# A change to a kernel

A Trainium2 kernel in raw Bass. Each change is traced through the code before it is run; then its result is given, and at the end why.

## The inputs

From the reference program:

~~~python
kernel_name = 'mk_hybrid_d1_jaxref_r8_27d63e'
~~~

The reference program's inputs, by name, type and shape:

~~~text
L0_attn_a_x: float32 [1, 2048, 128]
L0_attn_a_qkv_w: float32 [384, 128]
L0_attn_a_qkv_b: float32 [384]
L0_attn_a_proj_w: float32 [128, 128]
L0_attn_a_proj_b: float32 [128]
L0_attn_b_w_qkv: float32 [384, 128]
L0_attn_b_w_proj: float32 [128, 128]
L0_attn_b_b_proj: float32 [128]
L0_ffn_W_r: float32 [128, 128]
L0_ffn_W_k: float32 [128, 128]
L0_ffn_W_v: float32 [128, 128]
L0_ffn_mu_r: float32 [128]
L0_ffn_mu_k: float32 [128]
~~~

## The kernel

This version passes the check below. Parts that the changes do not touch are left out, as marked.

~~~python
from contextlib import ExitStack
import concourse.bass as bass
from concourse import mybir
ALU = mybir.AluOpType
ACT = mybir.ActivationFunctionType
AX = mybir.AxisListType
F32 = mybir.dt.float32
BF16 = mybir.dt.bfloat16
P = 128
N = 2048
C = 128
H = 16
D = C // H
NT = N // P
CHUNKS = 4
TPC = NT // CHUNKS
CW = N // CHUNKS
QUADS = 4
HQ = H // QUADS
UNITS = CHUNKS * QUADS
STEPS = NT
LN_EPS = 1e-5
Z_EPS = 2.0 ** -23
SCALE = float(D) ** -0.5
SL = 64
S_MAX = 32
S_C = 40
SCORE_BANKS = 3
PROBS = 8
LEAD = STEPS + 3
SUMS_STEP = 2
ATT_STEP = 4
PROJ_STEP = 6
QUERY_STEPS = (8, 10)
STACK_STEP = 14
B_PAIR = 0
B_RING = 4
B_OUT = 7
B_XT = 2
B_K, B_Q, B_V = 4, 5, 6
W_COLS = {}
for _name, _n in (("qkv", 3 * C), ("qkv_b", 3 * C), ("proj", C), ("proj_b", C), ("lin_qkv", 3 * C), ("lin_proj", C),
                  ("lin_proj_b", C), ("r", C), ("k", C), ("v", C), ("mu", 2)):
    W_COLS[_name] = (sum(n for _, n in W_COLS.values()), _n)
W_TOTAL = sum(n for _, n in W_COLS.values())
W_FIRST = 6 * C
K_COS, K_SIN, K_IDENT, K_BLOCK, K_TOTAL = 0, 64, 128, 256, 384
def ring_places(first, last):
    places, at = {}, 0
    for n in range(first, last + 1):
        for kt in range(STEPS):
            before, after = [], []
            if kt == ATT_STEP and n % QUADS == 0 and n > 0:
                before = [("att", n, t) for t in range(TPC)]
            if kt in QUERY_STEPS and n + 2 < UNITS:
                before = [("queries", n + 2, QUERY_STEPS.index(kt))]
            if kt == STACK_STEP and n + 1 < UNITS:
                before, after = [("stack", n + 1, 0)], [("stack", n + 1, 1)]
            for key in before + [("scores", n, kt, h) for h in range(HQ)] + after:
                places[key] = at
                at += 1
    return places, at
def build(nc, x_in, w_in, k_in, out):
    ctx = ExitStack()
    with ctx:
        def sb(name, shape, dt):
            return ctx.enter_context(nc.sbuf_tensor(name, shape, dt))
        def sem(name):
            return ctx.enter_context(nc.semaphore(name))
        ps = ctx.enter_context(nc.psum_tensor("ps", [P, 8, 512], F32))
# ... lines 71 to 89 left out
        kn_raw = sb("kn_raw", [P, NT * H * SL // 2], F32)
# ... lines 91 to 97 left out
        probs = kn_raw[:, 0:PROBS * 512].rearrange("p (b n) -> p b n", b=PROBS)
        at = PROBS * 512
        ot = kn_raw[:, at:at + 2 * 512].rearrange("p (b n) -> p b n", b=2)
        at += 2 * 512
        attn = kn_raw[:, at:at + CW].rearrange("p (t c) -> p t c", t=TPC)
        at += CW
        attT = kn_raw[:, at:at + 512]
        def wcol(name, a=0, b=None):
            at, n = W_COLS[name]
            return w[:, at + a:at + (n if b is None else b)]
        ident = kc[:, K_IDENT:K_IDENT + P]
        cos = kc[:, K_COS:K_COS + 64].rearrange("p (t i) -> p t i", t=NT)
        sin = kc[:, K_SIN:K_SIN + 64].rearrange("p (t i) -> p t i", t=NT)
        block_mask = kc[:, K_BLOCK:K_BLOCK + P]
# ... lines 112 to 153 left out
        chain = sem("dve_chain")
        pair_s = sem("pair_ready")
        pair_used = sem("pair_used")
        max_s = sem("max_ready")
        ring_s = sem("ring_ready")
        ring_used = sem("ring_used")
        pv_s = sem("sums_step_done")
        ot_s = sem("sums_stored")
        on_s = sem("sums_turned")
        attn_s = sem("attn_ready")
        proj_s = sem("proj_ready")
        x1_s = sem("x1_ready")
        mix_s = sem("mixed_weights_ready")
        r_s, kk_s, v_s = sem("r_ready"), sem("k_ready"), sem("v_ready")
        sg_s, kr_s, ks_s = sem("sigmoid_ready"), sem("relu_ready"), sem("square_ready")
        xf_s = sem("ffn_added")
        q3_s, kv3_s = sem("lin_q_ready"), sem("lin_kv_ready")
# ... lines 171 to 183 left out
        tail_items, _ = ring_places(3 * QUADS + 1, UNITS - 1)
# ... lines 185 to 189 left out
        class Part:
            def __init__(self, first, last, items, start, c=0, per_c=0):
                self.first, self.last, self.items, self.start, self.c, self.per = first, last, items, start, c, per_c
            def unit(self, n, times=1, plus=0):
                if self.per:
                    return self.c * (QUADS * times) + (n * times + plus)
                return n * times + plus
            def ring(self, key, plus=1):
                v = self.start + self.items[key] + plus
                return self.c * self.per + v if self.per else v
            def bank(self, key):
                return B_RING + (self.start + self.items[key]) % SCORE_BANKS
            def a_step(self, n, kt):
                s = n * STEPS + kt + LEAD
                if not self.per and s >= UNITS * STEPS:
                    return None
                return s // STEPS, s % STEPS
            def more(self, n, k):
                return bool(self.per) or n + k < UNITS
            def chunk_tile(self, n, t):
                if self.per:
                    return self.c * TPC + (TPC * (n // QUADS) + t)
                return TPC * (n // QUADS) + t
        def attention(eng, step):
            for n in range(0, 1):
                for kt in range(STEPS):
                    step(Part(0, 0, head_items, RING0), n, kt)
            with eng.Fori(0, CHUNKS - 1) as c:
                part = Part(1, QUADS, body_items, RING0 + head_n, c, body_n)
                for n in range(1, QUADS + 1):
                    for kt in range(STEPS):
                        step(part, n, kt)
            start = RING0 + head_n + (CHUNKS - 1) * body_n
            part = Part(3 * QUADS + 1, UNITS - 1, tail_items, start)
            for n in range(3 * QUADS + 1, UNITS):
                for kt in range(STEPS):
                    step(part, n, kt)
            return part
        def before():
            return Part(0, 0, {key: i for i, key in enumerate(start_keys)}, 0)
        @block.sync
# ... lines 231 to 244 left out
        def _(pool):
            links = [0]
            def link(ins):
                links[0] += 1
                ins.then_inc(pool_chain, 1)
                pool.wait_ge(pool_chain, links[0])
            def pads(raw):
                words = raw[:, :].rearrange("p (g s) -> p g s", s=SL // 2)
                pool.memset(words[:, :, S_MAX // 2:S_C // 2], 0.0)
                return pool.memset(words[:, :, (S_C + 16) // 2:], 0.0)
            def root(q):
                pool.wait_ge(stats_s, q + 1)
                if q >= 1:
                    pool.wait_ge(rstd_s, q)
                link(pool.tensor_scalar(ve[:, :], mv[:, q % CHUNKS, :, 1], LN_EPS, None, ALU.add))
                pool.tensor_tensor(rstd[:, q % CHUNKS, :], ve[:, :], neghalf[:, :], ALU.pow).then_inc(rstd_s, 1)
# ... lines 261 to 268 left out
            def stack_q(i):
# ... lines 270 to 286 left out
                if i == 0:
                    ins.then_inc(q_turned, 1)
                    return
                link(ins)
# ... lines 291 to 307 left out
            for i in range(CHUNKS):
                pool.wait_ge(qv_taken, 2 * i + 2)
                v = vt[:, i * TPC:(i + 1) * TPC, :, 0:D]
                bias = wcol("qkv_b", 2 * C, 3 * C).rearrange("p (h d) -> p h d", h=H).unsqueeze(1)
                pool.tensor_tensor(v, v, bias.broadcast_to([P, TPC, H, D]), ALU.add).then_inc(values_s, 1)
            for i in range(1, CHUNKS):
                pool.wait_ge(q_split, i)
# ... lines 315 to 317 left out
            pb = wcol("proj_b").unsqueeze(1).broadcast_to([P, NT, C])
            pool.tensor_tensor(x[:, :, :], x[:, :, :], pb, ALU.add).then_inc(xb_s, 1)
            for q in range(CHUNKS, 4 * CHUNKS):
                root(q)
        @block.scalar
        def _(act):
            def store_ht(q, dst, bank=B_OUT):
                act.wait_ge(xt_s, q + 1)
                act.activation(dst, ps[:, bank, :], ACT.Copy).then_inc(ht_s, 1)
            def store_qv(i):
                act.wait_ge(qv_mm, 2 * i + 1)
                act.activation(qraw[:, i], ps[:, B_Q, :].rearrange("p (t c) -> p t c", t=TPC),
                               ACT.Copy).then_inc(qv_taken, 1)
                act.wait_ge(qv_mm, 2 * i + 2)
                act.activation(vt[:, i * TPC:(i + 1) * TPC, :, 0:D],
                               ps[:, B_V, :].rearrange("p (t h d) -> p t h d", t=TPC, h=H), ACT.Copy).then_inc(qv_taken, 1)
            def repeats(i):
                act.wait_ge(split_s, i + 1)
                t = slice(i * TPC, (i + 1) * TPC)
                k = kn[:, t, :, :]
                for to, of in ((16, 0), (24, 8), (S_C + 8, 0)):
                    last = act.activation(k[:, :, :, to:to + D], k[:, :, :, of:of + D], ACT.Copy)
                last.then_inc(dups_s, 1)
            def keys_of(bank, g, i):
                src = ps[:, bank, :].bitcast(BF16).rearrange("p (a n) -> p a n", a=2)
                return act.activation(kb[:, 2 * g:2 * g + 2, i * CW:(i + 1) * CW], src, ACT.Copy)
            def first_keys(i):
                act.wait_ge(kt_s, i + 1)
                keys_of(B_OUT, 0, i).then_inc(kt_used, 1)
            def first_queries():
                act.wait_ge(q0t_s, 1)
                act.wait_ge(pads_s, 2)
                src = ps[:, B_PAIR, :].bitcast(BF16).rearrange("p (a n) -> p a n", a=2)
                for odd in range(2):
                    rows = slice(SL * odd, SL * odd + SL)
                    last = act.activation(qa[rows, 0, odd:HQ:2, :], src[rows], ACT.Copy)
                last.then_inc(q0_s, 1)
            def first_ht(i):
                store_ht(i, ht0[:, 1 + i * CW:1 + (i + 1) * CW], B_XT + i % 2)
# ... lines 357 to 372 left out
            first_keys(3)
            def store_queries(part, n, a):
                act.wait_ge(ring_s, part.ring(("queries", n, a)))
                src = ps[:, part.bank(("queries", n, a)), 0:CW // 2].bitcast(BF16)
                for odd in range(2):
                    rows = slice(SL * odd, SL * odd + SL)
                    last = act.activation(qa[rows, n % 2, 2 * a + odd, :], src[rows, :], ACT.Copy)
                last.then_inc(ring_used, 1)
            def store_stack(part, n, a):
                act.wait_ge(ring_s, part.ring(("stack", n, a)))
                src = ps[:, part.bank(("stack", n, a)), 0:CW // 2].bitcast(BF16)
                act.activation(qb[:, n % 2, a, :], src, ACT.Copy).then_inc(ring_used, 1)
            def store_sums(part, n):
                act.wait_ge(pv_s, part.unit(n, STEPS, STEPS))
                act.activation(ot[:, n % 2, :], ps[:, B_OUT, :], ACT.Copy).then_inc(ot_s, 1)
            def step(part, n, kt):
                if ("att", n, 0) in part.items and kt == ATT_STEP:
                    for t in range(TPC):
                        act.wait_ge(ring_s, part.ring(("att", n, t)))
                        act.activation(attT[:, t * P:(t + 1) * P], ps[:, part.bank(("att", n, t)), 0:P],
                                       ACT.Copy).then_inc(ring_used, 1)
                if kt in QUERY_STEPS and part.more(n, 2):
                    store_queries(part, n + 2, QUERY_STEPS.index(kt))
                if kt == STACK_STEP and part.more(n, 1):
                    store_stack(part, n + 1, 0)
                for h in range(HQ):
                    key = ("scores", n, kt, h)
                    act.wait_ge(ring_s, part.ring(key))
                    j = (n * STEPS + kt) * HQ + h
                    if h == 0 and n * STEPS + kt >= PROBS // HQ:
                        act.wait_ge(pv_s, part.unit(n, STEPS, kt - PROBS // HQ + 1))
                    act.activation(probs[:, j % PROBS, :], ps[:, part.bank(key), :], ACT.Exp,
                                   scale=SCALE).then_inc(ring_used, 1)
                if kt == 0 and n >= 1:
                    store_sums(part, n - 1)
                if kt == STACK_STEP and part.more(n, 1):
                    store_stack(part, n + 1, 1)
            start = before()
            act.wait_ge(pads_s, 3)
            for key in start_keys:
                if key[0] == "keys":
                    act.wait_ge(ring_s, start.ring(key))
                    keys_of(start.bank(key), *key[1:]).then_inc(ring_used, 1)
                elif key[0] == "queries":
                    store_queries(start, *key[1:])
                else:
                    store_stack(start, *key[1:])
            end = attention(act, step)
            store_sums(end, UNITS - 1)
            act.wait_ge(on_s, UNITS + 1)
            act.activation(attT, ps[:, B_RING, :], ACT.Copy).then_inc(ot_s, 1)
            def ffn(s, i):
                q = CHUNKS * s + i
                act.wait_ge(r_s, q + 1)
                if q >= 2:
                    act.wait_ge(xf_s, q - 1)
                act.activation(sg[:, i % 2, :], ps[:, 0 + 3 * (i % 2), :], ACT.Sigmoid).then_inc(sg_s, 1)
                act.wait_ge(kk_s, q + 1)
                if q >= 1:
                    act.wait_ge(ks_s, q)
                act.activation(kr, ps[:, 1 + 3 * (i % 2), :], ACT.Relu).then_inc(kr_s, 1)
                act.wait_ge(kr_s, q + 1)
                if q >= 2:
                    act.wait_ge(v_s, q - 1)
                act.activation(ks[:, i % 2, :], kr, ACT.Square).then_inc(ks_s, 1)
            def ht_tail(stage, i):
                dst = ht1 if stage % 2 == 0 else ht0
                store_ht(CHUNKS * (stage + 1) + i, dst[:, 1 + i * CW:1 + (i + 1) * CW])
# ... lines 441 to 445 left out
            for i in range(CHUNKS + 1):
                if i < CHUNKS:
                    ht_tail(1, i)
                if i >= 1:
                    j = i - 1
                    act.wait_ge(q3_s, j + 1)
                    act.activation(qt[:, j * CW:(j + 1) * CW], ps[:, 0, :], ACT.Relu).then_inc(q3a_s, 1)
                    act.wait_ge(kv3_s, j + 1)
                    if j >= 2:
                        act.wait_ge(ctx_s, j - 1)
                    kv = ps[:, 1:3, :].rearrange("p b (t c) -> p (b t) c", t=2)
                    act.activation(kn3[:, j % 2, :, :], kv[:, :, 0:C], ACT.Relu)
                    act.activation(vn3[:, j % 2, :, 0:C], kv[:, :, C:2 * C], ACT.Copy).then_inc(kv3a_s, 1)
            for i in range(CHUNKS):
                act.wait_ge(lt_s, i + 1)
                act.activation(att3[:, i % 2, :], ps[:, 4 + i % 2, :], ACT.Copy).then_inc(lta_s, 1)
                if i >= 1:
                    ht_tail(2, i - 1)
# ... lines 464 to 467 left out
        def _(pe):
            pe.wait_ge(k_s, 16)
            pe.wait_ge(identb_s, 1)
            def turn_xn(q, bank=B_OUT, free=None):
                pe.wait_ge(xn_s, q + 1)
                free = q if free is None else free
                if free > 0:
                    pe.wait_ge(ht_s, free)
                for t in range(TPC):
                    last = pe.transpose(ps[:, bank, t * P:(t + 1) * P], xn[:, q % 2, t, :], ident)
                last.then_inc(xt_s, 1)
            def qkv(i):
# ... lines 480 to 482 left out
                for bank, m, free, ready in ((B_K, 1, k_taken, k_mm), (B_Q, 0, qv_taken, qv_mm),
                                             (B_V, 2, qv_taken, qv_mm)):
                    if i >= 1:
                        pe.wait_ge(free, i if free is k_taken else 2 * i - 1 + (m == 2))
                    for t in range(TPC):
                        tile = i * TPC + t
                        last = pe.matmul(ps[:, bank, t * C:(t + 1) * C], ht0[:, 1 + tile * P:1 + (tile + 1) * P],
                                         wcol("qkv", m * C, (m + 1) * C), start=True, stop=True)
                    last.then_inc(ready, 1)
            def turn_keys(bank, g, i):
                dst = ps[:, bank, :].bitcast(BF16)
                for a in range(2):
                    for t in range(TPC):
                        src = kn_rows[:, i * TPC + t, 2 * SL * (2 * g + a):2 * SL * (2 * g + a + 1)]
                        at = a * CW + t * P
                        last = pe.transpose(dst[:, at:at + P], src, identb[:, :])
                return last
            def first_keys(i):
                pe.wait_ge(dups_s, i + 1)
                if i == 0:
                    pe.wait_ge(pads_s, 1)
                else:
                    pe.wait_ge(kt_used, i)
                turn_keys(B_OUT, 0, i).then_inc(kt_s, 1)
            def first_queries():
                pe.wait_ge(q_split, 1)
                dst = ps[:, B_PAIR, :].bitcast(BF16)
                for a in range(2):
                    for t in range(TPC):
                        at = a * CW + t * P
                        last = pe.transpose(dst[:, at:at + P], qn_rows[:, t, 2 * SL * a:2 * SL * (a + 1)], identb[:, :])
                last.then_inc(q0t_s, 1)
            def first_turn(i):
                turn_xn(i, B_XT + i % 2, i - 1)
# ... lines 517 to 527 left out
            first_keys(2)
            def turn_q(part, key):
                _, n, a = key
                free = part.ring(key, 1 - SCORE_BANKS)
                if not isinstance(free, int) or free > 0:
                    pe.wait_ge(ring_used, free)
                if key[0] == "queries":
                    pe.wait_ge(q_split, part.c + (n // QUADS + 1))
                pe.sem_inc(turns_begun, 1)
                dst = ps[:, part.bank(key), :].bitcast(BF16)
                h = SL * (HQ * (n % QUADS) + 2 * a)
                for t in range(TPC):
                    rows = qn_rows[:, bass.ds(part.chunk_tile(n, t), 1), :].rearrange("p a s -> p (a s)")
                    last = pe.transpose(dst[:, t * P:(t + 1) * P], rows[:, h:h + 2 * SL], identb[:, :])
                last.then_inc(ring_s, 1)
            def max_scores(part, n, s, pr):
                j, t = divmod(s, TPC)
                if not (isinstance(part.unit(n), int) and n == 0 and s == 0):
                    pe.wait_ge(pair_used, part.unit(n, 2 * STEPS, 2 * s - 1 + pr))
                for a in range(2):
                    last = pe.matmul(ps[:, B_PAIR + 2 * pr + a, :], qa[:, n % 2, 2 * pr + a, t * P:(t + 1) * P],
                                     kb[:, 2 * (n % QUADS) + pr, j * CW:(j + 1) * CW], start=True, stop=True)
                last.then_inc(pair_s, 1)
            def sums(part, n, kt):
                g = n % QUADS
                if kt == 0 and n >= 1:
                    pe.wait_ge(ot_s, part.unit(n, 1, 0))
                pe.wait_ge(ring_used, part.ring(("scores", n, kt, HQ - 1)))
                for h in range(HQ):
                    j = (n * STEPS + kt) * HQ + h
                    last = pe.matmul(ps[32 * h:32 * h + 32, B_OUT, :], vt[:, kt, HQ * g + h, :],
                                     probs[:, j % PROBS, :], start=(kt == 0), stop=(kt == STEPS - 1))
                last.then_inc(pv_s, 1)
            def turn_sums(part, n, pairs):
                pe.wait_ge(ot_s, part.unit(n, 1, 1))
                pe.wait_ge(pair_used, pairs)
                for t in range(TPC):
                    last = pe.transpose(ps[:, B_PAIR, t * P:(t + 1) * P], ot[:, n % 2, t * P:(t + 1) * P], ident)
                last.then_inc(on_s, 1)
            def step(part, n, kt):
                a = part.a_step(n, kt)
                def maximum(pr):
                    if a is None:
                        return
                    if pr == 0:
                        if kt == SUMS_STEP + 1 and n >= 1:
                            pe.wait_ge(attn_s, part.unit(n, 1, 0))
                        if kt == PROJ_STEP + 1 and n >= 1 and n % QUADS == 0:
                            pe.wait_ge(x1_s, part.unit(n, 1, 0) // QUADS)
                        if a[1] == 0:
                            key = ("queries", a[0], 1)
                            pe.wait_ge(ring_used, part.ring(key) if key in part.items else before().ring(key))
                    max_scores(part, *a, pr)
                def scores(heads):
                    for h in heads:
                        key = ("scores", n, kt, h)
                        pe.wait_ge(ring_used, part.ring(key, 1 - SCORE_BANKS))
                        rows = slice(SL * (h % 2), SL * (h % 2) + SL)
                        pe.matmul(ps[:, part.bank(key), :], kb[rows, 2 * (n % QUADS) + h // 2, kt * P:(kt + 1) * P],
                                  qb[rows, n % 2, h // 2, :], start=True, stop=True).then_inc(ring_s, 1)
                late = kt in (SUMS_STEP + 1, PROJ_STEP + 1)
                if not late:
                    maximum(0)
                if kt == ATT_STEP and n >= 1 and n % QUADS == 0:
                    turn_attn(part, n)
                if kt in QUERY_STEPS and part.more(n, 2):
                    turn_q(part, ("queries", n + 2, QUERY_STEPS.index(kt)))
                if kt == STACK_STEP and part.more(n, 1):
                    pe.wait_ge(max_s, part.unit(n, 1, 2))
                    turn_q(part, ("stack", n + 1, 0))
                scores((0, 1))
                maximum(0 if late else 1)
                scores((2, 3))
                if kt >= 1:
                    sums(part, n, kt - 1)
                elif n > part.first:
                    sums(part, n - 1, STEPS - 1)
                elif n >= 1:
                    carried_sums(part, n)
                if late:
                    maximum(1)
                if kt == SUMS_STEP and n >= 1:
                    turn_sums(part, n - 1, part.unit(n, 2 * STEPS, 2 * (kt + LEAD) + 1) if a else 2 * UNITS * STEPS)
                if kt == PROJ_STEP and n >= 1 and n % QUADS == 0:
                    project(part, n)
                if kt == STACK_STEP and part.more(n, 1):
                    turn_q(part, ("stack", n + 1, 1))
            def carried_sums(part, n):
                g = (n - 1) % QUADS
                pe.wait_ge(ring_used, part.ring(("scores", n, 0, 0), 0))
                for h in range(HQ):
                    j = ((n - 1) * STEPS + STEPS - 1) * HQ + h
                    last = pe.matmul(ps[32 * h:32 * h + 32, B_OUT, :], vt[:, STEPS - 1, HQ * g + h, :],
                                     probs[:, j % PROBS, :], start=False, stop=True)
                last.then_inc(pv_s, 1)
            def turn_attn(part, n):
                pe.wait_ge(attn_s, part.unit(n, 1, 0))
                for t in range(TPC):
                    pe.wait_ge(ring_used, part.ring(("att", n, t), 1 - SCORE_BANKS))
                    pe.transpose(ps[:, part.bank(("att", n, t)), 0:P], attn[:, t, :], ident).then_inc(ring_s, 1)
            def project(part, n):
                pe.wait_ge(ring_used, part.ring(("att", n, TPC - 1)))
                pe.wait_ge(pair_used, part.unit(n, 2 * STEPS, 2 * (PROJ_STEP + LEAD) + 1))
                for t in range(TPC):
                    last = pe.matmul(ps[:, B_PAIR, t * P:(t + 1) * P], attT[:, t * P:(t + 1) * P], wcol("proj"),
                                     start=True, stop=True)
                last.then_inc(proj_s, 1)
            start = before()
            items = iter(start_keys)
            def turn_next():
                key = next(items)
                if key[0] != "keys":
                    turn_q(start, key)
                    return
                free = start.ring(key, 1 - SCORE_BANKS)
                if free > 0:
                    pe.wait_ge(ring_used, free)
                turn_keys(start.bank(key), *key[1:]).then_inc(ring_s, 1)
            pe.wait_ge(q0_s, 1)
            pe.wait_ge(ht_s, CHUNKS)
            for s in range(LEAD):
                if s < STEPS and s % TPC == 0:
                    pe.wait_ge(kt_used, s // TPC + 1)
                if s == STEPS:
                    pe.wait_ge(ring_used, start.ring(("queries", 1, 1)))
                for pr in range(2):
                    max_scores(start, s // STEPS, s % STEPS, pr)
# ... lines 655 to 660 left out
                elif s == LEAD - 2:
                    pe.wait_ge(max_s, 1)
                    for a in range(2):
                        turn_next()
            pe.wait_ge(values_s, CHUNKS)
            pe.wait_ge(w2_s, 16)
            pe.wait_ge(ring_used, RING0)
            end = attention(pe, step)
            sums(end, UNITS - 1, STEPS - 1)
            pe.wait_ge(attn_s, UNITS - 1)
            turn_sums(end, UNITS - 1, 2 * UNITS * STEPS)
            pe.wait_ge(attn_s, UNITS)
            for t in range(TPC):
                last = pe.transpose(ps[:, B_RING, t * P:(t + 1) * P], attn[:, t, :], ident)
            last.then_inc(on_s, 1)
            pe.wait_ge(ot_s, UNITS + 1)
            for t in range(TPC):
                last = pe.matmul(ps[:, B_PAIR, t * P:(t + 1) * P], attT[:, t * P:(t + 1) * P], wcol("proj"),
                                 start=True, stop=True)
            last.then_inc(proj_s, 1)
            def natural(bank, groups, width=P):
                for t in range(TPC):
                    for m, (z, at, wt) in enumerate(groups):
                        last = pe.matmul(ps[:, bank, t * width:(t + 1) * width], z[:, at + t * P:at + (t + 1) * P],
                                         wt, start=(m == 0), stop=(m == len(groups) - 1))
                return last
            def ffn_rk(s, ht, i):
                q = CHUNKS * s + i
                b = 3 * (i % 2)
                pe.wait_ge(ht_s, CHUNKS * (1 + 2 * s) + i + 1)
                if q >= 2:
                    pe.wait_ge(ks_s, q - 1)
                natural(b, ((ht, 1 + i * CW, wmix[:, 0, :]), (ht, i * CW, wmix[:, 1, :]))).then_inc(r_s, 1)
                pe.matmul(ps[:, b + 1, :], wmix[:, 2, :], ht[:, 1 + i * CW:1 + (i + 1) * CW], start=True, stop=False)
                pe.matmul(ps[:, b + 1, :], wmix[:, 3, :], ht[:, i * CW:(i + 1) * CW], start=False,
                          stop=True).then_inc(kk_s, 1)
            def ffn_v(s, i):
                q = CHUNKS * s + i
                pe.wait_ge(ks_s, q + 1)
                if q >= 2:
                    pe.wait_ge(xf_s, q - 1)
                natural(2 + 3 * (i % 2), ((ks[:, i % 2, :], 0, wcol("v")),)).then_inc(v_s, 1)
            pe.wait_ge(mix_s, 1)
            pe.wait_ge(x1_s, CHUNKS)
            for i in range(CHUNKS + 2):
                if i < CHUNKS:
# ... lines 707 to 712 left out
            for i in range(CHUNKS + 2):
                if i < CHUNKS:
                    turn_xn(2 * CHUNKS + i)
                if 1 <= i <= CHUNKS:
# ... lines 717 to 720 left out
                    pe.matmul(ps[:, 0, :], wcol("lin_qkv", 0, C), ht0[:, 1 + j * CW:1 + (j + 1) * CW],
                              start=True, stop=True).then_inc(q3_s, 1)
                    for t in range(TPC):
                        last = pe.matmul(ps[:, 1 + t // 2, (t % 2) * 2 * C:(t % 2 + 1) * 2 * C],
# ... lines 725 to 735 left out
            def lin_out(i):
                if i >= 1:
                    pe.wait_ge(ln_s, i)
                for t in range(TPC):
                    last = pe.matmul(ps[:, t // 2, (t % 2) * 256:(t % 2) * 256 + C + H],
                                     qt[:, i * CW + t * P:i * CW + (t + 1) * P], ctxm, start=True, stop=True)
                last.then_inc(lo_s, 1)
            def lin_turn(i):
                pe.wait_ge(ln_s, i + 1)
                if i >= 2:
                    pe.wait_ge(lta_s, i - 1)
                for t in range(TPC):
                    last = pe.transpose(ps[:, 4 + i % 2, t * P:(t + 1) * P], at3[:, i % 2, t, :], ident)
                last.then_inc(lt_s, 1)
            def lin_proj(i):
                pe.wait_ge(lta_s, i + 1)
                if i >= 1:
                    pe.wait_ge(lx_s, i)
                natural(6, ((att3[:, i % 2, :], 0, wcol("lin_proj")),)).then_inc(lp_s, 1)
            pe.wait_ge(q3a_s, CHUNKS)
            lin_out(0)
# ... lines 757 to 770 left out
        def _(dve):
            links = [0]
            def link(ins):
                links[0] += 1
                ins.then_inc(chain, 1)
                dve.wait_ge(chain, links[0])
            dve.wait_ge(k_s, 16)
            dve.tensor_copy(identb[:, :], ident).then_inc(identb_s, 1)
            def ln_stats(q, i):
                if q >= 1:
                    dve.wait_ge(stats_s, q)
                if q >= CHUNKS:
                    dve.wait_ge(xn_s, q - CHUNKS + 1)
                for t in range(TPC):
                    ins = dve.bn_stats(stats[:, t, :], x[:, i * TPC + t, :])
                link(ins)
                for t in range(TPC):
                    ins = dve.bn_aggr(mv[:, q % CHUNKS, t, :], stats[:, t, :])
                ins.then_inc(stats_s, 1)
            def ln_apply(q, i):
                dve.wait_ge(rstd_s, q + 1)
                dve.wait_ge(stats_s, q + 1)
                if q >= 2:
                    dve.wait_ge(xt_s, q - 1)
                for t in range(TPC):
                    ins = dve.tensor_scalar(xn[:, q % 2, t, :], x[:, i * TPC + t, :], mv[:, q % CHUNKS, t, 0:1],
                                            rstd[:, q % CHUNKS, t:t + 1], ALU.subtract, ALU.mult)
                ins.then_inc(xn_s, 1)
            def stack_k(i):
                dve.wait_ge(k_mm, i + 1)
# ... lines 801 to 805 left out
                dve.tensor_tensor(kraw, ps[:, B_K, :].rearrange("p (t c) -> p t c", t=TPC), bias,
                                  ALU.add).then_inc(k_taken, 1)
                dve.wait_ge(k_taken, i + 1)
                v = kraw.rearrange("p t (g j two) -> p t g j two", g=H, two=2)
# ... lines 810 to 828 left out
            def take_x(i):
                dve.wait_ge(x_in_s[i], 16)
                ln_stats(i, i)
# ... lines 832 to 858 left out
            def take_max(part, n, s):
                j, t = divmod(s, TPC)
                for pr in range(2):
                    dve.wait_ge(pair_s, part.unit(n, 2 * STEPS, 2 * s + pr + 1))
                    dve.tensor_reduce(mpart[:, n % 2, t, 2 * pr:2 * pr + 2, j],
                                      ps[:, B_PAIR + 2 * pr:B_PAIR + 2 * pr + 2, :],
                                      AX.X, ALU.max).then_inc(pair_used, 1)
            LINKS_PER_UNIT = 3
            def put_max(part, n):
                g = n % QUADS
                before_ = part.unit(n, LINKS_PER_UNIT, links[0] - (1 if n else 0))
                dve.wait_ge(pair_used, part.unit(n, 2 * STEPS, 2 * STEPS))
                dve.tensor_reduce(negm[:, :, :], mpart[:, n % 2], AX.X, ALU.max, negate=True).then_inc(chain, 1)
                dve.wait_ge(chain, before_ + 1)
                tiles = bass.ds(part.chunk_tile(n, 0), TPC)
                slot = qn[:, tiles, HQ * g:HQ * g + HQ, S_MAX]
                dve.tensor_copy(slot, negm[:, :, :]).then_inc(chain, 1)
                dve.wait_ge(chain, before_ + 2)
                dve.tensor_tensor(qn[:, tiles, HQ * g:HQ * g + HQ, S_MAX + 1], negm[:, :, :], slot,
                                  ALU.subtract).then_inc(max_s, 1)
            def scale_sums(part, n):
                g = n % QUADS
                dve.wait_ge(on_s, part.unit(n, 1, 1))
                v = ps[:, B_PAIR, :].rearrange("p (t h s) -> p t h s", t=TPC, h=HQ)
                dve.reciprocal(rsum[:, :, :], v[:, :, :, D]).then_inc(chain, 1)
                ahead = min(n + 2, UNITS) if not part.per else None
                if ahead is not None:
                    dve.wait_ge(chain, links[0] + 2 * ahead + n + 1)
                else:
                    dve.wait_ge(chain, part.unit(n, LINKS_PER_UNIT, links[0] + 5))
                out_ = attn[:, :, 32 * g:32 * g + 32].rearrange(
                    "p t (h d) -> p t h d", h=HQ)
                dve.tensor_tensor(out_, v[:, :, :, 0:D], rsum[:, :, :].unsqueeze(3).broadcast_to([P, TPC, HQ, D]),
                                  ALU.mult).then_inc(attn_s, 1)
            def add_proj(part, n):
                dve.wait_ge(proj_s, part.unit(n, 1, 0) // QUADS if part.per else n // QUADS)
                dve.wait_ge(xb_s, 1)
                tiles = x[:, bass.ds(part.chunk_tile(n, -TPC), TPC), :]
                dve.tensor_tensor(tiles, tiles, ps[:, B_PAIR, :].rearrange("p (t c) -> p t c", t=TPC),
                                  ALU.add).then_inc(x1_s, 1)
            def step(part, n, kt):
                a = part.a_step(n, kt)
                if a is not None:
                    take_max(part, *a)
                    if a[1] == STEPS - 1:
                        put_max(part, a[0])
                if kt == SUMS_STEP and n >= 1:
                    scale_sums(part, n - 1)
                if kt == PROJ_STEP and n >= 1 and n % QUADS == 0:
                    add_proj(part, n)
            start = before()
            for s in range(LEAD):
                take_max(start, s // STEPS, s % STEPS)
                if s % STEPS == STEPS - 1:
                    put_max(start, s // STEPS)
            end = attention(dve, step)
            scale_sums(end, UNITS - 1)
            links[0] += 3 * UNITS
            dve.wait_ge(proj_s, CHUNKS)
            tiles = x[:, NT - TPC:NT, :]
            dve.tensor_tensor(tiles, tiles, ps[:, B_PAIR, :].rearrange("p (t c) -> p t c", t=TPC),
                              ALU.add).then_inc(x1_s, 1)
            dve.wait_ge(x1_s, CHUNKS)
            link(dve.tensor_scalar(onem, wcol("mu"), -1.0, 1.0, ALU.mult, ALU.add))
            for m, name in enumerate(("r", "k")):
                dve.tensor_scalar(wmix[:, 2 * m, :], wcol(name), wcol("mu", m, m + 1), None, ALU.mult)
                dve.tensor_scalar(wmix[:, 2 * m + 1, :], wcol(name), onem[:, m:m + 1], None, ALU.mult)
            dve.memset(ht1[:, 0:1], 0.0)
            dve.memset(vn3[:, :, :, C:C + 1], 1.0)
            dve.memset(ht0[:, 0:1], 0.0).then_inc(mix_s, 1)
            def ffn_add(s, i):
                q = CHUNKS * s + i
                t = slice(i * TPC, (i + 1) * TPC)
                dve.wait_ge(sg_s, q + 1)
                dve.wait_ge(v_s, q + 1)
                link(dve.tensor_tensor(vs, ps[:, 2 + 3 * (i % 2), :], sg[:, i % 2, :], ALU.mult))
                dve.tensor_tensor(x[:, t, :], x[:, t, :], vs.rearrange("p (t c) -> p t c", t=TPC),
                                  ALU.add).then_inc(xf_s, 1)
                dve.wait_ge(xf_s, q + 1)
            ln_stats(CHUNKS, 0)
# ... lines 939 to 956 left out
            def lin_scale(i):
                dve.wait_ge(lo_s, i + 1)
                if i >= 2:
                    dve.wait_ge(lt_s, i - 1)
                v = ps[:, 0:2, :].rearrange("p b (t c) -> p (b t) c", t=2)
                link(dve.tensor_scalar(zz[:, 0], v[:, :, C:C + H], Z_EPS, None, ALU.add))
                link(dve.reciprocal(zz[:, 1], zz[:, 0]))
                dve.tensor_tensor(at3[:, i % 2].rearrange("p t (h d) -> p t h d", h=H),
                                  v[:, :, 0:C].rearrange("p t (h d) -> p t h d", h=H),
                                  zz[:, 1].unsqueeze(3).broadcast_to([P, TPC, H, D]), ALU.mult).then_inc(ln_s, 1)
            def lin_add(i):
                t = slice(i * TPC, (i + 1) * TPC)
                dve.wait_ge(lp_s, i + 1)
                dve.tensor_tensor(x[:, t, :], x[:, t, :], ps[:, 6, :].rearrange("p (t c) -> p t c", t=TPC),
                                  ALU.add).then_inc(lx_s, 1)
                dve.wait_ge(lx_s, i + 1)
                ln_stats(3 * CHUNKS + i, i)
# ... lines 974 to 981 left out
def rope_tables():
    import numpy as np
    inv = (np.float32(1.0) / np.float32(10000.0) ** (np.arange(0, D, 2, dtype=np.float32) / np.float32(D))).astype(np.float32)
    freqs = (np.arange(N, dtype=np.float32)[:, None] * inv[None, :]).astype(np.float32)
    def lay(z):
        return z.astype(np.float32).reshape(NT, P, D // 2).transpose(1, 0, 2).reshape(P, NT * D // 2)
    return lay(np.cos(freqs.astype(np.float64))), lay(np.sin(freqs.astype(np.float64)))
def kernel(**inputs):
# ... lines 990 to 993 left out
    def rows(v):
        return np.broadcast_to(v[None, :], (P, v.shape[0]))
# ... lines 996 to 1009 left out
    args = [nc.dram_tensor(n, a.shape, mybir.dt.from_np(a.dtype), kind="ExternalInput").ap() for n, a in arrays.items()]
    out = nc.dram_tensor("out_dram", (N, C), F32, kind="ExternalOutput").ap()
# ... lines 1012 to 1015 left out
~~~

## The check

Each version is built for the chip and then run in the instruction-level simulator with its race detector on. The run must end, and the outputs must be finite and agree with the reference within bounds. A version can fail by a data race, a semaphore race, a deadlock, NaN or inf, wrong values, a read of memory that it has not written, or a refusal by the build. The simulator fills memory that was never written with NaN and refuses most reads of bytes that still belong to an earlier tile. The race detector takes semaphore waits and drains, with what follows from them, as order. Queue order serves between TensorE's matmuls and transposes, except in the row-tile case below; on another engine it does not order a compute instruction's write after an earlier compute instruction's read, whatever the distance. It also counts as data races, when nothing orders them, two engines on one PSUM bank and 32-partition quadrant, reads included; two matmuls from different row tiles of one tiling mode into one bank and quadrant; and two Pool instructions in which different Q7 cores both read or both write the same 16 partitions, the cores being counted from each operand's start partition. A wait on an engine's compute instruction covers its earlier compute instructions. Most reads of SBUF or PSUM bytes last written under another tensor's name are refused, padding included.

## Change 1, to the kernel above

~~~diff
--- before.py
+++ after.py
@@ -29,10 +29,10 @@
 PROBS = 8
 LEAD = STEPS + 3
 SUMS_STEP = 2
-ATT_STEP = 4
-PROJ_STEP = 6
-QUERY_STEPS = (8, 10)
-STACK_STEP = 14
+ATT_STEPS = (4, 5)
+PROJ_STEP = 7
+QUERY_STEPS = (9, 11)
+STACK_STEPS = (13, 14)
 B_PAIR = 0
 B_RING = 4
 B_OUT = 7
@@ -45,21 +45,27 @@
 W_TOTAL = sum(n for _, n in W_COLS.values())
 W_FIRST = 6 * C
 K_COS, K_SIN, K_IDENT, K_BLOCK, K_TOTAL = 0, 64, 128, 256, 384
+def beside(n, kt):
+    if kt == SUMS_STEP and n > 0:
+        return [("sums", n - 1)]
+    if kt in ATT_STEPS and n % QUADS == 0 and n > 0:
+        return [("att", n, ATT_STEPS.index(kt))]
+    if kt == PROJ_STEP and n % QUADS == 0 and n > 0:
+        return [("proj", n)]
+    if kt in QUERY_STEPS and n + 2 < UNITS:
+        return [("queries", n + 2, QUERY_STEPS.index(kt))]
+    if kt in STACK_STEPS and n + 1 < UNITS:
+        return [("stack", n + 1, STACK_STEPS.index(kt))]
+    return []
+LAST_ITEMS = [("sums", UNITS - 1), ("att", UNITS, 0), ("att", UNITS, 1), ("proj", UNITS)]
 def ring_places(first, last):
-    places, at = {}, 0
+    keys = []
     for n in range(first, last + 1):
         for kt in range(STEPS):
-            before, after = [], []
-            if kt == ATT_STEP and n % QUADS == 0 and n > 0:
-                before = [("att", n, t) for t in range(TPC)]
-            if kt in QUERY_STEPS and n + 2 < UNITS:
-                before = [("queries", n + 2, QUERY_STEPS.index(kt))]
-            if kt == STACK_STEP and n + 1 < UNITS:
-                before, after = [("stack", n + 1, 0)], [("stack", n + 1, 1)]
-            for key in before + [("scores", n, kt, h) for h in range(HQ)] + after:
-                places[key] = at
-                at += 1
-    return places, at
+            keys += [("scores", n, kt, h) for h in range(HQ)] + beside(n, kt)
+    if last == UNITS - 1:
+        keys += LAST_ITEMS
+    return {key: i for i, key in enumerate(keys)}, len(keys)
 def build(nc, x_in, w_in, k_in, out):
     ctx = ExitStack()
     with ctx:
@@ -101,7 +107,11 @@
         at += 2 * 512
         attn = kn_raw[:, at:at + CW].rearrange("p (t c) -> p t c", t=TPC)
         at += CW
-        attT = kn_raw[:, at:at + 512]
+        attT = kn_raw[:, at:at + CW]
+        at += CW
+        turned = kn_raw[:, at:at + 512]
+        at += 512
+        proj = kn_raw[:, at:at + CW]
         def wcol(name, a=0, b=None):
             at, n = W_COLS[name]
             return w[:, at + a:at + (n if b is None else b)]
@@ -159,9 +169,7 @@
         ring_used = sem("ring_used")
         pv_s = sem("sums_step_done")
         ot_s = sem("sums_stored")
-        on_s = sem("sums_turned")
         attn_s = sem("attn_ready")
-        proj_s = sem("proj_ready")
         x1_s = sem("x1_ready")
         mix_s = sem("mixed_weights_ready")
         r_s, kk_s, v_s = sem("r_ready"), sem("k_ready"), sem("v_ready")
@@ -382,19 +390,27 @@
                 act.wait_ge(ring_s, part.ring(("stack", n, a)))
                 src = ps[:, part.bank(("stack", n, a)), 0:CW // 2].bitcast(BF16)
                 act.activation(qb[:, n % 2, a, :], src, ACT.Copy).then_inc(ring_used, 1)
+            def store_beside(part, key):
+                what, n = key[:2]
+                if what == "queries":
+                    store_queries(part, n, key[2])
+                elif what == "stack":
+                    store_stack(part, n, key[2])
+                else:
+                    act.wait_ge(ring_s, part.ring(key))
+                    bank = ps[:, part.bank(key), :]
+                    if what == "sums":
+                        ins = act.activation(turned, bank, ACT.Copy)
+                    elif what == "att":
+                        half = CW // 2
+                        ins = act.activation(attT[:, key[2] * half:(key[2] + 1) * half], bank[:, 0:half], ACT.Copy)
+                    else:
+                        ins = act.activation(proj, bank, ACT.Copy)
+                    ins.then_inc(ring_used, 1)
             def store_sums(part, n):
                 act.wait_ge(pv_s, part.unit(n, STEPS, STEPS))
                 act.activation(ot[:, n % 2, :], ps[:, B_OUT, :], ACT.Copy).then_inc(ot_s, 1)
             def step(part, n, kt):
-                if ("att", n, 0) in part.items and kt == ATT_STEP:
-                    for t in range(TPC):
-                        act.wait_ge(ring_s, part.ring(("att", n, t)))
-                        act.activation(attT[:, t * P:(t + 1) * P], ps[:, part.bank(("att", n, t)), 0:P],
-                                       ACT.Copy).then_inc(ring_used, 1)
-                if kt in QUERY_STEPS and part.more(n, 2):
-                    store_queries(part, n + 2, QUERY_STEPS.index(kt))
-                if kt == STACK_STEP and part.more(n, 1):
-                    store_stack(part, n + 1, 0)
                 for h in range(HQ):
                     key = ("scores", n, kt, h)
                     act.wait_ge(ring_s, part.ring(key))
@@ -405,8 +421,8 @@
                                    scale=SCALE).then_inc(ring_used, 1)
                 if kt == 0 and n >= 1:
                     store_sums(part, n - 1)
-                if kt == STACK_STEP and part.more(n, 1):
-                    store_stack(part, n + 1, 1)
+                for key in beside(n, kt):
+                    store_beside(part, key)
             start = before()
             act.wait_ge(pads_s, 3)
             for key in start_keys:
@@ -419,8 +435,8 @@
                     store_stack(start, *key[1:])
             end = attention(act, step)
             store_sums(end, UNITS - 1)
-            act.wait_ge(on_s, UNITS + 1)
-            act.activation(attT, ps[:, B_RING, :], ACT.Copy).then_inc(ot_s, 1)
+            for key in LAST_ITEMS:
+                store_beside(end, key)
             def ffn(s, i):
                 q = CHUNKS * s + i
                 act.wait_ge(r_s, q + 1)
@@ -558,22 +574,47 @@
                     last = pe.matmul(ps[32 * h:32 * h + 32, B_OUT, :], vt[:, kt, HQ * g + h, :],
                                      probs[:, j % PROBS, :], start=(kt == 0), stop=(kt == STEPS - 1))
                 last.then_inc(pv_s, 1)
-            def turn_sums(part, n, pairs):
+            def ring_free(part, key):
+                pe.wait_ge(ring_used, part.ring(key, 1 - SCORE_BANKS))
+            def turn_sums(part, n):
+                key = ("sums", n)
                 pe.wait_ge(ot_s, part.unit(n, 1, 1))
-                pe.wait_ge(pair_used, pairs)
+                ring_free(part, key)
                 for t in range(TPC):
-                    last = pe.transpose(ps[:, B_PAIR, t * P:(t + 1) * P], ot[:, n % 2, t * P:(t + 1) * P], ident)
-                last.then_inc(on_s, 1)
+                    last = pe.transpose(ps[:, part.bank(key), t * P:(t + 1) * P], ot[:, n % 2, t * P:(t + 1) * P], ident)
+                last.then_inc(ring_s, 1)
+            def turn_attn(part, key):
+                _, n, half = key
+                pe.wait_ge(attn_s, part.unit(n, 1, 0))
+                ring_free(part, key)
+                for t in range(2):
+                    last = pe.transpose(ps[:, part.bank(key), t * P:(t + 1) * P], attn[:, 2 * half + t, :], ident)
+                last.then_inc(ring_s, 1)
+            def project(part, key):
+                pe.wait_ge(ring_used, part.ring(("att", key[1], 1)))
+                ring_free(part, key)
+                for t in range(TPC):
+                    last = pe.matmul(ps[:, part.bank(key), t * P:(t + 1) * P], attT[:, t * P:(t + 1) * P],
+                                     wcol("proj"), start=True, stop=True)
+                last.then_inc(ring_s, 1)
+            def do_beside(part, key):
+                what, n = key[:2]
+                if what == "sums":
+                    turn_sums(part, n)
+                elif what == "att":
+                    turn_attn(part, key)
+                elif what == "proj":
+                    project(part, key)
+                else:
+                    if what == "stack":
+                        pe.wait_ge(max_s, part.unit(n, 1, 1))
+                    turn_q(part, key)
             def step(part, n, kt):
                 a = part.a_step(n, kt)
                 def maximum(pr):
                     if a is None:
                         return
                     if pr == 0:
-                        if kt == SUMS_STEP + 1 and n >= 1:
-                            pe.wait_ge(attn_s, part.unit(n, 1, 0))
-                        if kt == PROJ_STEP + 1 and n >= 1 and n % QUADS == 0:
-                            pe.wait_ge(x1_s, part.unit(n, 1, 0) // QUADS)
                         if a[1] == 0:
                             key = ("queries", a[0], 1)
                             pe.wait_ge(ring_used, part.ring(key) if key in part.items else before().ring(key))
@@ -585,18 +626,9 @@
                         rows = slice(SL * (h % 2), SL * (h % 2) + SL)
                         pe.matmul(ps[:, part.bank(key), :], kb[rows, 2 * (n % QUADS) + h // 2, kt * P:(kt + 1) * P],
                                   qb[rows, n % 2, h // 2, :], start=True, stop=True).then_inc(ring_s, 1)
-                late = kt in (SUMS_STEP + 1, PROJ_STEP + 1)
-                if not late:
-                    maximum(0)
-                if kt == ATT_STEP and n >= 1 and n % QUADS == 0:
-                    turn_attn(part, n)
-                if kt in QUERY_STEPS and part.more(n, 2):
-                    turn_q(part, ("queries", n + 2, QUERY_STEPS.index(kt)))
-                if kt == STACK_STEP and part.more(n, 1):
-                    pe.wait_ge(max_s, part.unit(n, 1, 2))
-                    turn_q(part, ("stack", n + 1, 0))
+                maximum(0)
                 scores((0, 1))
-                maximum(0 if late else 1)
+                maximum(1)
                 scores((2, 3))
                 if kt >= 1:
                     sums(part, n, kt - 1)
@@ -604,14 +636,8 @@
                     sums(part, n - 1, STEPS - 1)
                 elif n >= 1:
                     carried_sums(part, n)
-                if late:
-                    maximum(1)
-                if kt == SUMS_STEP and n >= 1:
-                    turn_sums(part, n - 1, part.unit(n, 2 * STEPS, 2 * (kt + LEAD) + 1) if a else 2 * UNITS * STEPS)
-                if kt == PROJ_STEP and n >= 1 and n % QUADS == 0:
-                    project(part, n)
-                if kt == STACK_STEP and part.more(n, 1):
-                    turn_q(part, ("stack", n + 1, 1))
+                for key in beside(n, kt):
+                    do_beside(part, key)
             def carried_sums(part, n):
                 g = (n - 1) % QUADS
                 pe.wait_ge(ring_used, part.ring(("scores", n, 0, 0), 0))
@@ -620,18 +646,6 @@
                     last = pe.matmul(ps[32 * h:32 * h + 32, B_OUT, :], vt[:, STEPS - 1, HQ * g + h, :],
                                      probs[:, j % PROBS, :], start=False, stop=True)
                 last.then_inc(pv_s, 1)
-            def turn_attn(part, n):
-                pe.wait_ge(attn_s, part.unit(n, 1, 0))
-                for t in range(TPC):
-                    pe.wait_ge(ring_used, part.ring(("att", n, t), 1 - SCORE_BANKS))
-                    pe.transpose(ps[:, part.bank(("att", n, t)), 0:P], attn[:, t, :], ident).then_inc(ring_s, 1)
-            def project(part, n):
-                pe.wait_ge(ring_used, part.ring(("att", n, TPC - 1)))
-                pe.wait_ge(pair_used, part.unit(n, 2 * STEPS, 2 * (PROJ_STEP + LEAD) + 1))
-                for t in range(TPC):
-                    last = pe.matmul(ps[:, B_PAIR, t * P:(t + 1) * P], attT[:, t * P:(t + 1) * P], wcol("proj"),
-                                     start=True, stop=True)
-                last.then_inc(proj_s, 1)
             start = before()
             items = iter(start_keys)
             def turn_next():
@@ -667,17 +681,8 @@
             pe.wait_ge(ring_used, RING0)
             end = attention(pe, step)
             sums(end, UNITS - 1, STEPS - 1)
-            pe.wait_ge(attn_s, UNITS - 1)
-            turn_sums(end, UNITS - 1, 2 * UNITS * STEPS)
-            pe.wait_ge(attn_s, UNITS)
-            for t in range(TPC):
-                last = pe.transpose(ps[:, B_RING, t * P:(t + 1) * P], attn[:, t, :], ident)
-            last.then_inc(on_s, 1)
-            pe.wait_ge(ot_s, UNITS + 1)
-            for t in range(TPC):
-                last = pe.matmul(ps[:, B_PAIR, t * P:(t + 1) * P], attT[:, t * P:(t + 1) * P], wcol("proj"),
-                                 start=True, stop=True)
-            last.then_inc(proj_s, 1)
+            for key in LAST_ITEMS:
+                do_beside(end, key)
             def natural(bank, groups, width=P):
                 for t in range(TPC):
                     for m, (z, at, wt) in enumerate(groups):
@@ -878,8 +883,8 @@
                                   ALU.subtract).then_inc(max_s, 1)
             def scale_sums(part, n):
                 g = n % QUADS
-                dve.wait_ge(on_s, part.unit(n, 1, 1))
-                v = ps[:, B_PAIR, :].rearrange("p (t h s) -> p t h s", t=TPC, h=HQ)
+                dve.wait_ge(ring_used, part.ring(("sums", n)))
+                v = turned.rearrange("p (t h s) -> p t h s", t=TPC, h=HQ)
                 dve.reciprocal(rsum[:, :, :], v[:, :, :, D]).then_inc(chain, 1)
                 ahead = min(n + 2, UNITS) if not part.per else None
                 if ahead is not None:
@@ -891,20 +896,19 @@
                 dve.tensor_tensor(out_, v[:, :, :, 0:D], rsum[:, :, :].unsqueeze(3).broadcast_to([P, TPC, HQ, D]),
                                   ALU.mult).then_inc(attn_s, 1)
             def add_proj(part, n):
-                dve.wait_ge(proj_s, part.unit(n, 1, 0) // QUADS if part.per else n // QUADS)
+                dve.wait_ge(ring_used, part.ring(("proj", n)))
                 dve.wait_ge(xb_s, 1)
                 tiles = x[:, bass.ds(part.chunk_tile(n, -TPC), TPC), :]
-                dve.tensor_tensor(tiles, tiles, ps[:, B_PAIR, :].rearrange("p (t c) -> p t c", t=TPC),
-                                  ALU.add).then_inc(x1_s, 1)
+                dve.tensor_tensor(tiles, tiles, proj.rearrange("p (t c) -> p t c", t=TPC), ALU.add).then_inc(x1_s, 1)
             def step(part, n, kt):
                 a = part.a_step(n, kt)
                 if a is not None:
                     take_max(part, *a)
                     if a[1] == STEPS - 1:
                         put_max(part, a[0])
-                if kt == SUMS_STEP and n >= 1:
+                if kt == SUMS_STEP + 1 and n >= 1:
                     scale_sums(part, n - 1)
-                if kt == PROJ_STEP and n >= 1 and n % QUADS == 0:
+                if kt == PROJ_STEP + 1 and n >= 1 and n % QUADS == 0:
                     add_proj(part, n)
             start = before()
             for s in range(LEAD):
@@ -914,10 +918,7 @@
             end = attention(dve, step)
             scale_sums(end, UNITS - 1)
             links[0] += 3 * UNITS
-            dve.wait_ge(proj_s, CHUNKS)
-            tiles = x[:, NT - TPC:NT, :]
-            dve.tensor_tensor(tiles, tiles, ps[:, B_PAIR, :].rearrange("p (t c) -> p t c", t=TPC),
-                              ALU.add).then_inc(x1_s, 1)
+            add_proj(end, UNITS)
             dve.wait_ge(x1_s, CHUNKS)
             link(dve.tensor_scalar(onem, wcol("mu"), -1.0, 1.0, ALU.mult, ALU.add))
             for m, name in enumerate(("r", "k")):
~~~

### Trace

1. Hunks in order.
- Constants: ATT_STEPS (4, 5), PROJ_STEP 7, QUERY_STEPS (9, 11), STACK_STEPS (13, 14).
- `beside` and `LAST_ITEMS` add ring items "sums", "att" (two halves) and "proj"; `ring_places` puts each after its step's four scores.
- `turned` and `proj` are new slices of `kn_raw`.
- `on_s` and `proj_s` go.
- ACT: `store_beside` copies ring banks to `turned`, `attT`, `proj`, qa and qb, incrementing `ring_used`.
- PE: `turn_sums`, `turn_attn` and `project` move from B_PAIR to the ring. Waits on `attn_s`, `x1_s` and `pair_used` go from `maximum`, `turn_sums` and `project`; `late` goes.
- PE tail: the hand-written end becomes a loop over `LAST_ITEMS`; `wait_ge(attn_s, UNITS - 1)` goes.
- DVE: `scale_sums` reads `turned`, `add_proj` reads `proj`, both gated on `ring_used` and one step after their item's step.

2. Does `kn_raw` hold the new slices? It has 16·16·32 = 8192 words. probs 4096, ot 1024, attn 512, attT 512, turned 512 and proj 512 sum to 7168. They fit, under the same tensor name. The old key reads by PE precede: ACT waits `ring_s` for each start key before it enters `attention`.

3. Does the ring order agree on both engines? PE step: scores 0,1, `maximum(1)`, scores 2,3, sums, then `do_beside`. ACT step: four Exp, `store_sums` at kt 0 (not a ring item), then `store_beside`. `ring_places` lists scores, then beside. Head (unit 0) has queries 2 and stack 1; body units 1..4 have sums 0..3, and att 4 and proj 4; tail units 13..15 have sums 12..14 plus four last items. In the body `n + 2 < UNITS` is always true with n ≤ 4, as it should be for real units up to 12. Orders agree. Each bank is rewritten only after `ring(key, 1 - SCORE_BANKS)`, that is, after ACT has used the item three places back.

4. Is stack ordered after its maximum? `do_beside` for ("stack", n+1) waits `max_s` ≥ `unit(n+1, 1, 1)` = n+2, equal to the old `unit(n, 1, 2)`. DVE reaches s = 16n+kt+19 = 16(n+1)+15 at kt = 12, so `put_max(n+1)` raises `max_s` to n+2 there, before PE's wait at kt 13. No cycle. At kt 13 `maximum(0)` has a[1] = 0 with a[0] = n+2 and waits for ("queries", n+2, 1), an item of kt 11, already issued. Scores of (n+1, 0, 0) cover items three back; the last stack lies five back, so qb is stored.

5. Chain counts in DVE: at (n+1, 3) `put_max` has run for units 0..n+1, giving 2(n+2), plus n+1 reciprocals. `links[0] + 2 * ahead + n + 1` is still exact with the move from step 2 to 3, since kt 12 is the only `put_max` step. Body form: 3n+5 for unit n, the same.

6. attn, attT and proj. PE turns attn at (4, 4) after `attn_s` ≥ 4, set by `scale_sums(3)` at DVE (4, 3), which needs only sums 3 from (4, 2). The next attn write, `scale_sums(4)`, waits `ring_used` for sums 4, which ACT increments after both att items, so PE's reads are covered. `project` waits ("att", n, 1); ACT rewrites attT four units later, past proj's `ring_s`. `proj` is read by DVE at (n, 8) and rewritten four units later, past PE's `max_s` wait at (n, 13), which covers DVE's earlier instructions. For the last one, DVE's read at (12, 8) precedes the `put_max` at (12, 12). Closed.

7. B_PAIR and the end. B_PAIR is now used only by maxima and by the FFN, which starts after `x1_s` ≥ CHUNKS. `add_proj(end, UNITS)` uses `chunk_tile(16, -4)` = 4·4−4 = 12, the last four tiles. Fp32 copies from PSUM to SBUF on ACT and SBUF operands on DVE are legal. att writes 256 of 512 columns and ACT reads `bank[:, 0:half]`, exactly those.

8. `turned` is a single buffer. RAW: ACT writes, increments `ring_used`; DVE waits `ring(("sums", n))`. Closed. WAR question: what keeps ACT's copy for sums n+1 behind DVE's two reads for sums n? ACT waits only `ring_s` in `store_beside`. PE's `turn_sums` waits `ot_s` and `ring_free`, both raised by ACT. So the order has to come from another PE wait on DVE between the two.

9. Middle trip: sums 5 is written to `turned` at (6, 2) and read by DVE at (6, 3). PE at (6, 13) waits `max_s` ≥ 8, raised by DVE at (6, 12), after those reads. Sums 6 at (7, 2) follows through `ring_s`. Closed. The same holds up to sums 14: `scale_sums(13)` at (14, 3) precedes `put_max(15)` at (14, 12), and PE waits `max_s` ≥ 16 at (14, 13).

10. Last trip: sums 14 is copied to `turned` at (15, 2) and `scale_sums(14)` reads it at DVE (15, 3). In unit 15 PE's `a_step` gives s ≥ 256 for all kt, hence None: no `pair_used` wait. `beside(15, kt)` has only the sums item: 17 < 16 and 16 < 16 fail, and 15 % 4 is not 0, so there is no `max_s` wait and no attn wait. Sums use `ring_used` and `ot_s`, scores use `ring_used`: all ACT increments. Then LAST_ITEMS begins with ("sums", 15): PE `turn_sums` waits `ot_s` ≥ 16 and `ring_free`, and ACT then runs `act.activation(turned, bank, ACT.Copy)`. ACT's own waits in unit 15 are `ring_s` and `pv_s`, from PE. The first wait on DVE is `attn_s` ≥ 16 in ("att", 16, 0), after that copy has been allowed to start.

11. Could any earlier DVE increment cover the read? The last `max_s` and `pair_used` increments come at (14, 12), before `scale_sums(14)`. Its only later increments are `chain` and `attn_s` = 15, and the removed `pe.wait_ge(attn_s, UNITS - 1)` was the wait on it. Nothing replaces that wait. The reads (`v[:, :, :, D]` and `v[:, :, :, 0:D]`) and ACT's write share bytes with no order between them. The skill's overview says engines run in parallel and synchronise only through semaphores. The roughly twelve steps between them give time, not order.

12. The left-out lines of stack_k, stack_q and the tail are not changed and add no wait inside unit 15's printed loop. Most of the change holds: ring counts, stack timing, attn, attT and proj are all ordered. The fault is the final reuse of `turned`: ACT's write for sums 15 against DVE's reads for sums 14, unordered on every schedule. In practice DVE will probably have finished, so values should be right, but the race detector goes by waits. The forecast is a data race reported on `kn_raw` at the end of attention.

Verdict before the run: it fails with a data race (chance of passing: 5 in 100).

### Result

The version failed with a data race.

~~~text
RaceCondition: Single-core race (core 0)
WRITE(kn_raw) without proper synchronization with prior op READ(kn_raw) which is DVE instruction #692, but this WRITE is only synchronized with DVE instructions through #691.
Prior Instruction I-7941 : DVE Reciprocal wait:S[ring_used]>=1070 out=[dt.float32@rsum_set:[[16, 128], [1, 16]]] in=[dt.float32@kn_raw_set+6152:[[8192, 128], [32, 16]]]  update:S[dve_chain]++1
Current Instruction I-2296 : ACT Activation wait:S[ring_ready]>=1123 out=[dt.float32@kn_raw_set+6144:[[8192, 128], [1, 512]]] in=[dt.float32@ps_set+2048:[[4096, 128], [1, 512]], 0, 1, 0] func=ActivationFunctionType.Copy  update:S[ring_used]++1
~~~

## Trying a fix

Step 10 found this fault. ACT Activation I-2296 writes `turned` (`kn_raw` word 6144) after `ring_ready`>=1123, sums 15. DVE Reciprocal I-7941 waits `ring_used`>=1070, sums 14, 53 items earlier. PE must wait for `attn_s` at UNITS - 1 before sums 15.

~~~diff
--- before.py
+++ after.py
@@ -682,4 +682,5 @@
             end = attention(pe, step)
             sums(end, UNITS - 1, STEPS - 1)
+            pe.wait_ge(attn_s, UNITS - 1)
             for key in LAST_ITEMS:
                 do_beside(end, key)
~~~

`scale_sums(14)` raises `attn_s` to 15 after both reads of `turned`; PE's wait and `ring_s` carry that to ACT's copy. The same path orders the last reciprocal's write of `rsum` after the previous multiply's read. DVE needs only sums 14 to get there, so no cycle arises, and no count or space changes. The remaining risk is a hidden fault in the last projection or in left-out tail lines sharing `kn_raw`; it looks small. Chance of passing: 92 in 100.

The patched version passed the check.

The run confirms that PE's wait closes the reported race, and the detector finds no other; the patched version was not run on a chip. The patch cures the fault and restores one deleted line. It rules out any overlap of PE's transposes for sums 15 with DVE's multiply for sums 14. The same wait on ACT before its loop over `LAST_ITEMS` would also order the copy. The `rsum` order that the forecast names was tested by no run alone.

## Why change 1 failed

The rule is the check's: semaphore waits make order. The Trainium skill's architecture page calls unsynced concurrent access to the same memory a real hazard. Before the change, PE's end waited for DVE's last multiply but one before it turned the last unit's sums over the same B_PAIR bank. On a chip the outcome is not known from a run; 52 Exp instructions lie between, so damage is improbable.

The trace in hindsight. The forecast was right. Steps 10 and 11 decided it, and step 9's account of the earlier units holds.

Step 7 is false in "used only by maxima and by the FFN". `first_queries` also transposes into B_PAIR, before `pe.wait_ge(q0_s, 1)`, and the linear stage uses bank 0. Neither brings in a fault.

Step 1 is false where it says that `turn_attn` moves from B_PAIR. The earlier `turn_attn` already wrote `part.bank(("att", n, t))`, a ring bank, and its four items became two; `turn_sums` and `project` are the ones that move. The forecast does not rest on this.

Step 12 rested partly on left-out lines, which it named. The check found no other race in the patched version.

To carry over. When a result moves from a PSUM bank to a single SBUF buffer and the old waits go, find for each rewrite the wait, or chain of waits, that covers the last reader, and trace the final unit separately, where the loop's incidental waits have stopped.
